# Expert stage moved one body earlier, with scatter, gather, combine and code schedules retimed to match

A Trainium2 kernel in raw Bass, reviewed for correctness before it was run.

## The reference

~~~python
import numpy as np
import jax
import jax.numpy as jnp
def _softmax(x, axis=-1):
    return jax.nn.softmax(x, axis=axis)
def _gelu(x):
    return jax.nn.gelu(x, approximate=True)
def _silu(x):
    return jax.nn.silu(x)
def _sigmoid(x):
    return jax.nn.sigmoid(x)
def _layernorm(x, axis=-1, eps=1e-05):
    m = jnp.mean(x, axis=axis, keepdims=True)
    v = jnp.var(x, axis=axis, keepdims=True)
    return (x - m) / jnp.sqrt(v + eps)
def _scatter_add(tgt, idx, src, axis=0):
    return tgt.at[idx].add(src)
def _segment_sum(src, seg, n):
    return jax.ops.segment_sum(src, seg, n)
kernel_name = 'mk_conv_attn_hybrid_d2_conv_nchw256_r4_57004c'
def setup_inputs(seed: int=0):
    np.random.seed(seed)
    _w = jnp.asarray
    def _rec_inputs():
        import jax
        import jax.numpy as jnp
        _gk = jax.random.key(seed)
        x = -0.0002023 + 1 * jax.random.normal(jax.random.fold_in(_gk, 1), (8, 64, 56, 56), jnp.float32)
        return x
    x = _rec_inputs()
    def _L0_conv_setup():
        import jax, jax.numpy as jnp
        import numpy as np
        KH, KW = (3, 3)
        PAD = 1
        STRIDE = 1
        IN_CH, OUT_CH = (64, 64)
        SPARSITY = 0.9
        key = jax.random.key(seed)
        kx, kw, km = jax.random.split(key, 3)
        x = jax.random.normal(kx, (8, IN_CH, 56, 56), dtype=jnp.float32)
        in_feats = IN_CH * KH * KW
        w_dense = jax.random.normal(kw, (OUT_CH, in_feats), dtype=jnp.float32) * 0.05
        mask = (jax.random.uniform(km, (OUT_CH, in_feats)) > SPARSITY).astype(jnp.float32)
        weight = w_dense * mask
        return {'x': x, 'weight': weight}
    _L0_conv_all = _L0_conv_setup()
    _L0_conv_in = {k: v for k, v in _L0_conv_all.items() if k in ('weight',)}
    del _L0_conv_all
    def _L1_attn_setup():
        import jax, jax.numpy as jnp
        import numpy as np
        B, S, D = (4, 1024, 64)
        key = jax.random.key(seed)
        ks = jax.random.split(key, 7)
        s = 1.0 / np.sqrt(D)
        return {'x': jax.random.normal(ks[0], (B, S, D), dtype=jnp.float32), 'Wq': jax.random.normal(ks[1], (D, D), dtype=jnp.float32) * s, 'bq': jax.random.normal(ks[2], (D,), dtype=jnp.float32) * s, 'Wk': jax.random.normal(ks[3], (D, D), dtype=jnp.float32) * s, 'bk': jax.random.normal(ks[4], (D,), dtype=jnp.float32) * s, 'Wv': jax.random.normal(ks[5], (D, D), dtype=jnp.float32) * s, 'bv': jax.random.normal(ks[6], (D,), dtype=jnp.float32) * s}
    _L1_attn_all = _L1_attn_setup()
    _L1_attn_in = {k: v for k, v in _L1_attn_all.items() if k in ('Wq', 'bq', 'Wk', 'bk', 'Wv', 'bv')}
    del _L1_attn_all
    def _L1_ffn_setup():
        import jax, jax.numpy as jnp
        import numpy as np
        D_MODEL = 64
        N_EXPERTS = 16
        HIDDEN = 128
        SCALE = 0.02
        key = jax.random.key(seed)
        ks = jax.random.split(key, 5)
        x = jax.random.normal(ks[0], (4, 2048, D_MODEL), dtype=jnp.float32)
        gate_w = jax.random.normal(ks[1], (D_MODEL, N_EXPERTS), dtype=jnp.float32) * SCALE
        gate_b = jnp.zeros((N_EXPERTS,), dtype=jnp.float32)
        w1 = jax.random.normal(ks[2], (N_EXPERTS, D_MODEL, HIDDEN), dtype=jnp.float32) * SCALE
        w2 = jax.random.normal(ks[3], (N_EXPERTS, D_MODEL, HIDDEN), dtype=jnp.float32) * SCALE
        w3 = jax.random.normal(ks[4], (N_EXPERTS, HIDDEN, D_MODEL), dtype=jnp.float32) * SCALE
        return {'x': x, 'gate_w': gate_w, 'gate_b': gate_b, 'w1': w1, 'w2': w2, 'w3': w3}
    _L1_ffn_all = _L1_ffn_setup()
    _L1_ffn_in = {k: v for k, v in _L1_ffn_all.items() if k in ('gate_w', 'gate_b', 'w1', 'w2', 'w3')}
    del _L1_ffn_all
    return {'x': x, 'L0_conv_weight': _L0_conv_in['weight'], 'L1_attn_Wq': _L1_attn_in['Wq'], 'L1_attn_bq': _L1_attn_in['bq'], 'L1_attn_Wk': _L1_attn_in['Wk'], 'L1_attn_bk': _L1_attn_in['bk'], 'L1_attn_Wv': _L1_attn_in['Wv'], 'L1_attn_bv': _L1_attn_in['bv'], 'L1_ffn_gate_w': _L1_ffn_in['gate_w'], 'L1_ffn_gate_b': _L1_ffn_in['gate_b'], 'L1_ffn_w1': _L1_ffn_in['w1'], 'L1_ffn_w2': _L1_ffn_in['w2'], 'L1_ffn_w3': _L1_ffn_in['w3']}
def reference(x, L0_conv_weight, L1_attn_Wq, L1_attn_bq, L1_attn_Wk, L1_attn_bk, L1_attn_Wv, L1_attn_bv, L1_ffn_gate_w, L1_ffn_gate_b, L1_ffn_w1, L1_ffn_w2, L1_ffn_w3):
    import jax
    import jax.numpy as jnp
    def _L0_conv_ref(x, weight):
        import jax, jax.numpy as jnp
        import numpy as np
        KH, KW = (3, 3)
        PAD = 1
        STRIDE = 1
        IN_CH, OUT_CH = (64, 64)
        SPARSITY = 0.9
        patches = jax.lax.conv_general_dilated_patches(x, filter_shape=(KH, KW), window_strides=(STRIDE, STRIDE), padding=((PAD, PAD), (PAD, PAD)))
        B, F, Ho, Wo = patches.shape
        out = jnp.einsum('of,bfp->bop', weight, patches.reshape(B, F, Ho * Wo))
        return out.reshape(B, weight.shape[0], Ho, Wo)
    def _L1_attn_ref(x, Wq, bq, Wk, bk, Wv, bv):
        import jax, jax.numpy as jnp
        import numpy as np
        B, S, D = (4, 1024, 64)
        q = jnp.einsum('bsd,ed->bse', x, Wq) + bq
        k = jnp.einsum('bsd,ed->bse', x, Wk) + bk
        v = jnp.einsum('bsd,ed->bse', x, Wv) + bv
        scale = 1.0 / jnp.sqrt(jnp.float32(x.shape[-1]))
        scores = jnp.einsum('bqd,bkd->bqk', q, k) * scale
        attn = jax.nn.softmax(scores, axis=-1)
        return jnp.einsum('bqk,bkd->bqd', attn, v)
    def _L1_ffn_ref(x, gate_w, gate_b, w1, w2, w3):
        import jax, jax.numpy as jnp
        import numpy as np
        D_MODEL = 64
        N_EXPERTS = 16
        HIDDEN = 128
        SCALE = 0.02
        n_experts = w1.shape[0]
        logits = jnp.einsum('bsd,de->bse', x, gate_w) + gate_b
        probs = jax.nn.softmax(logits, axis=-1)
        top_probs, top_idx = jax.lax.top_k(probs, 2)
        top_probs = top_probs / jnp.sum(top_probs, axis=-1, keepdims=True)
        dispatch = jnp.sum(jax.nn.one_hot(top_idx, n_experts, dtype=x.dtype) * top_probs[..., None], axis=-2)
        h1 = jnp.einsum('bsd,edh->bseh', x, w1)
        h2 = jnp.einsum('bsd,edh->bseh', x, w2)
        hidden = jax.nn.silu(h1) * h2
        expert_out = jnp.einsum('bseh,eho->bseo', hidden, w3)
        return jnp.einsum('bseo,bse->bso', expert_out, dispatch)
    def _gn(v, G=32, eps=1e-05):
        B_, C_, H_, W_ = v.shape
        g = v.reshape(B_, G, C_ // G, H_, W_)
        m = jnp.mean(g, axis=(2, 3, 4), keepdims=True)
        s = jnp.var(g, axis=(2, 3, 4), keepdims=True)
        return ((g - m) / jnp.sqrt(s + eps)).reshape(v.shape)
    def _ln_c(v, eps=1e-06):
        m = jnp.mean(v, axis=1, keepdims=True)
        s = jnp.var(v, axis=1, keepdims=True)
        return (v - m) / jnp.sqrt(s + eps)
    def _ln_t(v, eps=1e-05):
        m = jnp.mean(v, axis=-1, keepdims=True)
        s = jnp.var(v, axis=-1, keepdims=True)
        return (v - m) / jnp.sqrt(s + eps)
    def _to_tokens(v):
        B_, C_, H_, W_ = v.shape
        return v.reshape(B_, C_, H_ * W_).transpose(0, 2, 1)
    def _from_tokens(t, like):
        B_, C_, H_, W_ = like.shape
        return t.transpose(0, 2, 1).reshape(B_, C_, H_, W_)
    x = x + _L0_conv_ref(_gn(x), L0_conv_weight)
    t = _to_tokens(x)
    t = t + _L1_attn_ref(_ln_t(t), L1_attn_Wq, L1_attn_bq, L1_attn_Wk, L1_attn_bk, L1_attn_Wv, L1_attn_bv)
    t = t + _L1_ffn_ref(_ln_t(t), L1_ffn_gate_w, L1_ffn_gate_b, L1_ffn_w1, L1_ffn_w2, L1_ffn_w3)
    x = _from_tokens(t, x)
    return x
_drawn_inputs = setup_inputs
def setup_inputs(seed=0):
    import zlib
    import numpy as np
    out = dict(_drawn_inputs(seed))
    spreads = {'L1_ffn_gate_b': (0.0, 0.8)}
    factors = {'L1_attn_bq': 3.664,
     'L1_attn_bk': 8.0,
     'L1_ffn_gate_w': 8.0,
     'L1_ffn_w1': 8.0,
     'L1_ffn_w2': 8.0,
     'L1_ffn_w3': 8.0}
    for name, (base, spread) in spreads.items():
        noise = np.random.default_rng([zlib.crc32(name.encode()), seed]).standard_normal(out[name].shape)
        drawn = base * np.exp(spread * noise) if base else spread * noise
        out[name] = jnp.asarray(drawn.astype(out[name].dtype))
    for name, factor in factors.items():
        out[name] = (out[name] * factor).astype(out[name].dtype)
    return out
~~~

## The kernel before

This version passed the check below.

Parts that the change does not touch are left out, as marked.

~~~python
import concourse.bass as bass
from concourse import mybir
from contextlib import ExitStack
f32 = mybir.dt.float32
f32r = mybir.dt.float32r
i32 = mybir.dt.int32
u32 = mybir.dt.uint32
ALU = mybir.AluOpType
ACT = mybir.ActivationFunctionType
AX = mybir.AxisListType
BATCHES, CHANNELS, SIDE = 8, 64, 56
TOKENS = SIDE * SIDE
ROWS = 8
CHUNK = ROWS * SIDE
CHUNKS = TOKENS // CHUNK
ALL = BATCHES * CHUNKS
TILE = 112
PER = CHUNK // TILE
TILES = TOKENS // TILE
PAD = SIDE + 2
TAPS = 9
KERNEL = 3
EXPERTS, HIDDEN, TOP = 16, 128, 2
SLOTS = 128
SORTED_MOST = TOP * TOKENS // SLOTS + EXPERTS - 1
SLICE = -(-SORTED_MOST // CHUNKS)
PAIRS = SLICE // 2
SORTED_TILES = SLICE * CHUNKS
DIGIT = EXPERTS.bit_length() - 1
FX_PARTS = ((0, 3), (3, PAIRS))
FIRST_PART = 4
def most_tiles(chunks):
    return -(-TOP * chunks * CHUNK // SLOTS) + EXPERTS - 1
class Group:
    def __init__(self, image, first, chunks, tile, size):
        self.image, self.first, self.chunks, self.tile, self.size = image, first, chunks, tile, size
        self.end = CHUNKS * image + first + chunks
        self.pairs = -(-most_tiles(chunks) // 2)
        self.slices = [min(size, self.pairs - k) for k in range(0, self.pairs, size)]
        self.part = slice(first * PER, (first + chunks) * PER)
        self.tiles = chunks * PER
        self.routed_at, self.room = self.end, tile + 2 * self.pairs
LONE_PAIRS = 4
GROUPS = [Group(image, 0, CHUNKS, 0, PAIRS) for image in range(BATCHES - 1)]
GROUPS.append(Group(BATCHES - 1, 0, FIRST_PART, 0, LONE_PAIRS))
GROUPS.append(Group(BATCHES - 1, FIRST_PART, CHUNKS - FIRST_PART, 2 * GROUPS[-1].pairs, LONE_PAIRS))
GROUP_SLICES = [(g, k, pairs) for g, group in enumerate(GROUPS) for k, pairs in enumerate(group.slices)]
SLICES = len(GROUP_SLICES)
SLICES_BEFORE = [sum(len(group.slices) for group in GROUPS[:g]) for g in range(len(GROUPS) + 1)]
LONE, DOUBLE = SLICES_BEFORE[BATCHES - 1], SLICES_BEFORE[BATCHES - 2]
SORTED_ROOM = [max(group.tile + 2 * group.pairs for group in GROUPS if group.image % 2 == p) for p in range(2)]
assert SORTED_MOST == most_tiles(CHUNKS)
def group_of(m):
    return next(g for g, group in enumerate(GROUPS) if m < group.end)
def fx_buffer(e):
    return (e - DOUBLE) % 2 if e >= DOUBLE else 0
def fx_loads(e, part):
    return sum(1 for k in range(e + 1) if fx_buffer(k) == fx_buffer(e) and GROUP_SLICES[k][2] > FX_PARTS[part][0])
OCOLS = CHANNELS + 1
XN2S = CHUNKS + 1
GN_EPS, LN_EPS = 1e-5, 1e-5
ONE = 1
ROWS_MOVED = 16 * TOP * PER
assert SLICE % 2 == 0 and TOKENS % CHUNK == 0
LAG = {"pre": -CHUNKS, "post": 1, "experts": CHUNKS + 4}
SCATTERED_TO = (0, 0, 9, 19, PER * CHUNKS)
COMBINES = {4: ((1, 0),), 5: ((0, 1), (1, 2)), 6: ((0, 3), (1, 4)), 8: ((0, 5), (1, 6))}
COMBINES_LAST = {4: ((1, 0),), 5: ((0, 1), (1, 2)), 6: ((0, 3), (1, 4)), 7: ((0, 5),), 8: ((0, 6),)}
GATHERS = {4: (0, 1), 5: (2, 3), 6: (4, 5), 7: (6,)}
NORM2_AT, NORM1_AT, RSTD_AT = 7, 11, 14
MOVES_AT = {4: (13, 16, 19, 22), 8: (1, 4, 8, 12, 15, 17, 19, 21), 9: (1, 4, 8, 11, 13, 15, 17, 19, 21),
            10: (0, 2, 4, 8, 12, 14, 16, 18, 20, 22)}
MOVES_AT_STORED = (4, 8, 12, 14, 16, 18, 20, 22)
COMBINE_AT, COMBINED_AT = (0, 18, 21), (2, 21, 23)
LATE = ALL + 5
LATE_CHUNK = ALL - 2 * CHUNKS
TURN = LONE + LAG["experts"]
EXPERTS_END = SLICES + LAG["experts"]
CODES_AT = {CHUNKS * (g + 1) + 3: g for g in range(BATCHES - 1)}
CODES_AT.update({GROUPS[-2].routed_at + 1: BATCHES - 1, TURN: BATCHES})
SCATTERS_LAST = {GROUPS[-2].routed_at + 1: (0, 1), GROUPS[-2].routed_at + 2: (2, 3), ALL: (4, 5, 6)}
LAST = LATE + 2 * CHUNKS - 1
STEPS = [(0, "pre", "normed"), (1, "pre", "conv"), (2, "pre", "convolved"), (3, "pre", "tokens"),
         (4, "post", "attended"), (4, "post", "residual"), (6, "post", "norm2a"), (7, "post", "norm2b"), (8, "post", "apply2"),
         (9, "stats", "stats"), (10, "post", "turned2"), (10, "pre", "norm1a"), (11, "post", "gate"), (11, "pre", "norm1b"),
         (12, "post", "logits"), (13, "stats", "mean"), (13, "stats", "deviation"), (14, "stats", "variance"), (14, "stats", "scale"),
         (14, "pre", "apply1"), (15, "post", "picked"), (16, "pre", "turned"), (16, "post", "compared"), (16, "post", "gate_exp"),
         (17, "post", "gates")]
EXPERT_STEPS = sorted(
    (3 + 4 * g + at, order, name, g) for g in range(PAIRS) for at, order, name in
    ((0, 1, "fx"), (1, 3, "hidden"), (2, 4, "gated"), (4, 0, "turn"), (min(6, 21 - 4 * g), 5, "down")))
QUERIES, QUERIES_LOW = 4, 3
TOKS = CHUNKS + 2
KEYS = slice(1, CHANNELS)
MAX_TO, MAX_TO_FEW = 22, 21
ASK_AT = 7
GROUP = 4
Z_AFTER = 2
PROBS = 7
KEY_TILES = -(-TOKENS // 128)
COMBINE_AT_LAST, COMBINED_AT_LAST = (KEY_TILES, KEY_TILES + 3), (KEY_TILES + 2, KEY_TILES + 5)
GIVING = TILES - KEY_TILES
OWN = PER - GIVING
GIVEN = 128 - TILE
FILLED = GIVING * TILE // GIVEN
LAST_GROUP = KEY_TILES // GROUP * GROUP - GROUP
assert 0 < GIVING < PER and FILLED <= KEY_TILES - OWN
WIDE = 128
FULL = CHUNK // WIDE
BOTH = FULL * CHUNKS
def passes(n):
    return BOTH + CHUNKS * (n % CHUNKS % 2 == 0)
def passes_before(n):
    return sum(passes(k) for k in range(n))
def early(n):
    return (4, 1, 5, 1, 5, 1, 5)[n % CHUNKS] if 2 <= n < ALL else 0
def maximum_of(n, m):
    if n == 0:
        return divmod(m, FULL + 1)
    many = FULL * (CHUNKS - 1)
    if m < many or passes(n) == BOTH:
        return m // FULL, m % FULL
    return (m - many, FULL) if m < many + CHUNKS - 1 else (CHUNKS - 1, m - many - CHUNKS + 1)
def queries_of(n, j):
    c = n % CHUNKS
    first = c % QUERIES * CHUNK + j * WIDE + (CHUNK - FULL * WIDE) * (c % 2)
    return slice(first, first + (CHUNK - FULL * WIDE if c == CHUNKS - 1 and j == FULL else WIDE))
def wait_apart(engine, sem, value):
    engine.wait_ge(sem, value)
    engine.nop(nofuse=True)
def moved(count, parity):
    return (count + 1 - parity) // 2 * ROWS_MOVED
class Link:
    def __init__(self, engine, sem, start):
        self.engine, self.sem, self.start, self.count = engine, sem, start, 0
    def __call__(self, instruction, apart=False):
        instruction.then_inc(self.sem, 1)
        self.count += 1
        (wait_apart if apart else type(self.engine).wait_ge)(self.engine, self.sem, ONE + self.start + self.count)
class At:
    def __init__(self, u, c):
        self.u, self.c, self.static = u, c, isinstance(c, int)
        self.n = CHUNKS * u + c
        self.attends = 0 <= u < BATCHES
        self.beside = self.n < ALL
        self.ahead = self.attends and not (u == BATCHES - 1 and self.static and c == CHUNKS - 1)
        self.asks = self.attends and self.n + 2 < ALL
        self.routes = next((g for g, group in enumerate(GROUPS) if group.routed_at == self.n), None)
        self.ask_at = ASK_AT
        self.max_to = MAX_TO_FEW if passes(self.n + 1) == BOTH else MAX_TO
        self.next_u = u + 1 if self.static and c == CHUNKS - 1 else u
        self.next_c = 0 if self.static and c == CHUNKS - 1 else c + 1
    def index(self, stage):
        return min(max(self.n - LAG[stage], 0), SLICES if stage == "experts" else ALL)
    def active(self, stage):
        if stage == "stats":
            return 0 <= self.u + 2 < BATCHES
        return 0 <= self.n - LAG[stage] < (SLICES if stage == "experts" else ALL)
    def scatters(self):
        if self.n in SCATTERS_LAST:
            first = CHUNKS * (BATCHES - 1)
            return [(first + c, j) for c in SCATTERS_LAST[self.n] for j in range(PER)]
        if not 0 <= self.u - 1 < BATCHES - 1 or self.c + 1 >= len(SCATTERED_TO):
            return []
        return [(CHUNKS * (self.u - 1) + tile // PER, tile % PER)
                for tile in range(SCATTERED_TO[self.c], SCATTERED_TO[self.c + 1])]
    def gathers(self):
        if self.n >= ALL:
            return [k for _, k in At(*divmod(self.n + 1, CHUNKS)).combines()]
        return [CHUNKS * image + c for image, place in ((self.u - 3, self.c + CHUNKS), (self.u - 2, self.c))
                if 0 <= image < BATCHES - 2 for c in GATHERS.get(place, ())]
    def combines(self):
        if self.n >= LATE:
            return [(2, ALL - 2 * CHUNKS + self.n - LATE)] if self.n <= LAST else []
        for image, place in ((self.u - 3, self.c + CHUNKS), (self.u - 2, self.c)):
            table = COMBINES_LAST if image == BATCHES - 3 else COMBINES
            if place in table and 0 <= image < BATCHES - 2:
                return [(slot, CHUNKS * image + c) for slot, c in table[place]]
        return []
    def combine_at(self, place):
        return COMBINE_AT_LAST[place] if self.n == ALL else COMBINE_AT[place]
    def combined_at(self, place):
        return COMBINED_AT_LAST[place] if self.n == ALL else COMBINED_AT[place]
    def steps(self):
        return 2 * KEY_TILES if self.n == ALL else KEY_TILES
    def moves(self):
        out = [("scatter", m, j) for m, j in self.scatters()]
        back = [("gather", k, j) for k in self.gathers() for j in range(PER)]
        return [move for two in zip(back, out) for move in two] if len(back) == len(out) else back + out
    def moves_at(self):
        many = len(self.moves())
        if self.c == 4 and many == 2 * PER:
            return MOVES_AT_STORED
        return MOVES_AT[many] if many in MOVES_AT else [i * (KEY_TILES - 1) // many for i in range(many)]
    def stores(self):
        if self.attends:
            return [self] if self.active("experts") else []
        if self.n >= EXPERTS_END:
            return []
        ends = self.n in (TURN - 1, EXPERTS_END - 1)
        first = self.n if self.n in (ALL, TURN) else self.n - 1
        return [At(*divmod(n, CHUNKS)) for n in range(first, self.n + ends) if ALL <= n < EXPERTS_END]
    def combined_before(self):
        return sum(len(At(*divmod(n, CHUNKS)).combines()) for n in range(self.n))
    def batch(self, stage):
        return GROUPS[self.group()].image if stage == "experts" else (self.n - LAG[stage]) // CHUNKS
    def group(self):
        return GROUP_SLICES[self.index("experts")][0]
    def slice_tile(self):
        return GROUPS[self.group()].tile + GROUP_SLICES[self.index("experts")][1] * 2 * GROUPS[self.group()].size
    def pair_count(self):
        return GROUP_SLICES[self.index("experts")][2]
    def pairs_before(self):
        return sum(pairs for _, _, pairs in GROUP_SLICES[:self.index("experts")])
    def chunk(self, stage):
        if stage == "experts":
            return GROUP_SLICES[self.index("experts")][1]
        return self.index(stage) - CHUNKS * self.batch(stage)
def alone_pairs(at):
    bodies = range(ALL, TURN) if at.n < TURN else range(TURN, EXPERTS_END)
    return [(mine, pair) for mine in (At(*divmod(n, CHUNKS)) for n in bodies) for pair in range(mine.pair_count())]
def expert_steps(at):
    if at.beside:
        return [(i, name, at, pair) for i, _, name, pair in EXPERT_STEPS
                if at.active("experts") and pair < at.pair_count()]
    if not at.active("experts"):
        return []
    steps, pairs = [], alone_pairs(at)
    here = [k for k, (mine, _) in enumerate(pairs) if mine.n == at.n]
    if here[-1] == len(pairs) - 1:
        here += [len(pairs) + k for k in range(3)]
    for place, k in enumerate(here):
        for name, behind in (("fx", 0), ("hidden", 1), ("gated", 1), ("down", 3), ("turn", 2)):
            if 0 <= k - behind < len(pairs):
                steps.append((at.steps() - KEY_TILES + 1 + 4 * place, name) + pairs[k - behind])
    return steps
def iterations(body):
    for n in range(LAST + 1):
        body(At(*divmod(n, CHUNKS)))
FIRST = At(-2, CHUNKS - 1)
LEADS = [At(-1, c) for c in range(CHUNKS)]
ZEROS_AT = (1, 2, 3, 4)
ZEROS = [(p, c) for p in range(2) for c in range(-(-SORTED_ROOM[p] // SLICE))]
def build(nc, x, conv_w, wq, bq, wk, bk, wv, bv, gate_w, gate_b, w1, w2, w3, out):
    def scratch(name, shape):
        return nc.dram_tensor(name, shape, f32, kind="Internal").ap()
    sorted_x = [scratch(f"sorted_x{p}", (SORTED_ROOM[p] * SLOTS, 2 * CHANNELS)) for p in range(2)]
    sorted_y = [scratch(f"sorted_y{p}", (SORTED_ROOM[p] * SLOTS, CHANNELS)) for p in range(2)]
    kept = scratch("kept", (ALL, TILE, PER * CHANNELS))
    x_v = x.rearrange("b c h w -> b c (h w)")
    out_v = out.rearrange("b c h w -> b c (h w)")
    ctx = ExitStack()
    with ctx:
        def sb(name, shape, dt=f32):
            return ctx.enter_context(nc.sbuf_tensor(name, shape, dt))
        def pb(name, shape, dt=f32):
            return ctx.enter_context(nc.psum_tensor(name, shape, dt))
        ident = sb("ident", [128, 128])
        pair_mean = sb("pair_mean", [128, 128])
        before = sb("before", [TILE, TILE])
        ones = sb("ones", [TILE, TILE])
        minus_half = sb("minus_half", [128, PER])
        expert_i = sb("expert_i", [TILE, EXPERTS], i32)
        expert_f = sb("expert_f", [TILE, EXPERTS])
        tile_i = sb("tile_i", [TILE, SORTED_TILES], i32)
        tile_f = sb("tile_f", [TILE, SORTED_TILES])
        not_first = {n: sb(f"not_first{n}", [TILE, EXPERTS * n]) for n in sorted({group.tiles for group in GROUPS})}
        raw_w = sb("raw_w", [128, TAPS * CHANNELS])
        raw_a = sb("raw_a", [CHANNELS, 3, CHANNELS])
        wT = sb("wT", [128, 2, KERNEL, CHANNELS])
        wq_a = sb("wq_a", [CHANNELS, 2, CHANNELS])
        wk_a = sb("wk_a", [CHANNELS, 2, CHANNELS])
        wv_a = sb("wv_a", [CHANNELS, 2, CHANNELS])
        qk_hi = sb("qk_hi", [128, 128], f32r)
        qk_lo = sb("qk_lo", [128, 128], f32r)
        w_out = sb("w_out", [128, OCOLS])
        w12 = [sb(f"w12_{part}", [128, EXPERTS, 2 * HIDDEN], f32r) for part in ("hi", "lo")]
        w3s = sb("w3s", [HIDDEN, EXPERTS, CHANNELS])
        gate_s = sb("gate_s", [128, EXPERTS])
# ... lines 280 to 353 left out
        started = ctx.enter_context(nc.semaphore("started"))
# ... lines 355 to 366 left out
        s = {n: ctx.enter_context(nc.semaphore(n)) for n in names}
# ... lines 368 to 391 left out
        def _(sp):
# ... lines 393 to 419 left out
            def load_slice(at, part):
# ... lines 421 to 431 left out
                if e > DOUBLE:
                    wait_apart(sp, s["s_done"], ONE + (BATCHES - 1) * CHUNKS * KEY_TILES)
                    if e > DOUBLE + 1:
                        wait_apart(sp, s["fx_t_done"], ONE + at.pairs_before())
# ... lines 436 to 454 left out
            def give(at):
                wait_apart(sp, s["xn_ready"], ONE + at.index("pre") + 1)
                for q in range(TILE // GIVEN):
                    sp.dma_start(v_s[at.batch("pre") % 2][TILE:128, q:FILLED:TILE // GIVEN, :],
                                 v_give[q * GIVEN:(q + 1) * GIVEN, :, :]).then_inc(s["given"], 16)
            def store_experts(at):
# ... lines 461 to 471 left out
            def body(at, following=None):
                if at.active("stats"):
                    load_stats(at)
                for _, k in at.combines():
# ... lines 476 to 479 left out
                    sp.dma_start(tc[k % 2][:].rearrange("p a c -> p (a c)"),
                                 kept[bass.ds(k, 1)].rearrange("a p c -> (a p) c")).then_inc(s[f"tc_in{k % 2}"], 16)
                if at.active("post"):
                    r = at.index("post")
                    wait_apart(sp, s["o_used"], ONE + r + 1)
                    sp.dma_start(kept[bass.ds(r, 1)].rearrange("a p c -> (a p) c"),
                                 t_now[:].rearrange("p a c -> p (a c)")).then_inc(s["t_out_dma"], 16)
                if at.active("pre") and following is not None:
                    b, c = following
                    load_halo(b, c, at.index("pre") + 2)
                if at.active("pre") and at.c == CHUNKS - 1:
                    give(at)
                if 0 <= at.n < EXPERTS // 2:
                    load_expert_weights(at.n)
                early = at.combines() if at.n == ALL else []
                for place, k in early:
                    store_out(k)
                if at.n >= ALL:
                    load_slice(at, 0)
                    load_slice(at, 1)
                if not at.attends:
                    store_experts(at)
                if at.n < ALL:
                    load_slice(at, 0)
                for place, k in at.combines():
                    if place == 0 and not early:
                        store_out(k)
                if at.n < ALL:
                    load_slice(at, 1)
                for place, k in at.combines():
# ... lines 510 to 518 left out
            for at, nxt in zip(LEADS, LEADS[1:] + [At(0, 0)]):
                after = At(*divmod(nxt.n + 1, CHUNKS))
                load_halo(after.u + 1, after.c, at.index("pre") + 2)
                if nxt.u < 0:
                    load_stats(nxt)
            give(LEADS[-1])
            for n in range(LAST + 1):
                at, nxt = [At(*divmod(m, CHUNKS)) for m in (n, n + 2)]
                body(at, (nxt.u + 1, nxt.c) if nxt.u + 1 < BATCHES else None)
            sp.wait_ge(s["stored"], ONE + 16 * ALL)
        @block.gpsimd
        def _(pool):
# ... lines 531 to 615 left out
            def norm1(at):
                wait_apart(pool, s["ln_link"], ONE + (at.index("pre") + 1) * 6)
                g.tensor_tensor(ln_s[:, 3, :], ln_s[:, 2, :], minus_half[0:TILE, :], ALU.pow).then_inc(s["ln_rstd"], 1)
            def norm2(at):
                wait_apart(pool, s["ln2_link"], ONE + (at.index("post") + 1) * 6)
                g.tensor_tensor(ln2_s[:, 3, :], ln2_s[:, 2, :], minus_half[0:TILE, :], ALU.pow).then_inc(s["r_rstd"], 1)
            def group_rstd(b):
                wait_apart(pool, s["gn_var_ready"], ONE + b + 1)
                g.tensor_tensor(gn_rstd[:], gn_var[:], minus_half[:, 0:1], ALU.pow).then_inc(s["gn_rstd_ready"], 1)
            def body(at):
                if at.n == CHUNKS:
                    pool.wait_ge(s["zeroed"], 2 * 16 * len(ZEROS))
                events = []
                if at.active("post"):
                    events.append((NORM2_AT if at.attends else -1, 0, "norm2", None, None))
                if at.active("pre"):
                    events.append((NORM1_AT, 0, "norm1", None, None))
                if at.active("stats") and at.c == CHUNKS - 1:
# ... lines 634 to 660 left out
        def _(act):
            a = nc.scalar
            act.wait_ge(started, 1)
            def normed(at):
                n = at.index("pre")
                act.wait_ge(s["gn_scale_ready"], ONE + at.batch("pre") + 1)
                act.wait_ge(s[f"xh_in{n % 2}"], ONE + (n // 2 + 1) * 64)
                act.wait_ge(s["conv_done"], ONE + n)
# ... lines 669 to 674 left out
            def tokens(at):
                n = at.index("pre")
                if n >= TOKS:
                    act.wait_ge(s["o_used"], ONE + n - TOKS + 1)
# ... lines 679 to 682 left out
            def turned(at):
                n = at.index("pre")
                act.wait_ge(s["xt_done"], ONE + n + 1)
                for first, last, to in keys_of(at.batch("pre") % 2, at.c):
                    done = a.activation(to, ps_y[:, first:last].rearrange("p (t k) -> p t k", k=to.shape[2]), ACT.Copy)
                done.then_inc(s["k_ready"], 1)
            def turned2(at):
                r = at.index("post")
                act.wait_ge(s["r_t_done"], ONE + r + 1)
                act.wait_ge(s["logit_done"], ONE + r)
                a.activation(xn2T[:], ps_y[:, 0:CHUNK], ACT.Copy).then_inc(s["r_t_ready"], 1)
            def gate_exp(at):
                r = at.index("post")
                act.wait_ge(s["gate_d_ready"], ONE + r + 1)
                act.wait_ge(s["gate_ready"], ONE + r)
                a.activation(gate_e[:], gate_d[:], ACT.Exp).then_inc(s["gate_e_ready"], 1)
            def combined(k):
# ... lines 700 to 702 left out
                if k >= LATE_CHUNK:
                    wait_apart(act, s["out_ready"], ONE + k + 1)
                    act.dma_start(out_v[k // CHUNKS, :, cols(k % CHUNKS)], out_s[:]).then_inc(s["stored"], 16)
                    if k + 2 < ALL:
                        wait_apart(act, s["c_ready"], ONE + k + 1)
                        act.dma_start(tc[k % 2][:].rearrange("p a c -> p (a c)"),
# ... lines 709 to 742 left out
            def body(at):
                experts = expert_steps(at)
                for i in range(at.steps()):
                    if at.attends:
                        act.wait_ge(s["s_done"], ONE + at.n * KEY_TILES + (i + 1))
                        a.activation(prob[(at.n * KEY_TILES + i) % PROBS][:], ps_s[(at.n * KEY_TILES + i) % 2][:, 0:CHUNK], ACT.Exp).then_inc(s["p_ready"], 1)
                    if i == Z_AFTER and at.active("post"):
                        act.wait_ge(s["pv_done"], ONE + (at.index("post") + 1) * KEY_TILES)
                        act.wait_ge(s["outp_done"], ONE + at.index("post"))
                        a.activation(z_s[:], ps_o[:, 0:CHUNK], ACT.Copy).then_inc(s["z_ready"], 1)
                    for step, stage, name in STEPS:
# ... lines 754 to 778 left out
        def _(dve):
# ... lines 780 to 829 left out
            def border(at):
                n = at.index("pre")
                if at.c in (0, CHUNKS - 1):
                    dve.wait_ge(s["conv_done"], ONE + n)
                    edge = xg[0:64, 0:1, :] if at.c == 0 else xg[64:128, ROWS:ROWS + 1, :]
                    v.memset(edge, 0.0).then_inc(s["border_ready"], 1)
            def conv(at):
                n = at.index("pre")
                dve.wait_ge(s["conv_done"], ONE + n + 1)
                dve.wait_ge(s["tt_done"], ONE + n)
                v.tensor_tensor(x_conv[:], ps_z[:, 0:CHUNK // 2], x_now[:, n % 2, :], ALU.add)\
                    .then_inc(s["xconv_ready"], 1)
            def norm1a(at):
                n = at.index("pre")
                dve.wait_ge(s["tok_ready"], ONE + n + 1)
                centre(Link(dve, s["ln_link"], n * 6), tok[:, tokens_of(n), :], ln_c, ln_s)
            def norm1b(at):
                spread(Link(dve, s["ln_link"], at.index("pre") * 6 + 3), ln_c, ln_s)
            def apply1(at):
                n, p = at.index("pre"), at.batch("pre") % 2
                link = Link(dve, s["xn_link"], n * 2)
                dve.wait_ge(s["ln_rstd"], ONE + n + 1)
                if at.c < CHUNKS - 1:
                    parts = [(slice(0, PER), v_s[p][0:TILE, tiles(at.c), KEYS])]
                else:
                    parts = [(slice(0, OWN), v_s[p][0:TILE, KEY_TILES - OWN:KEY_TILES, KEYS]),
                             (slice(OWN, PER), v_give[:, :, KEYS])]
                    dve.wait_ge(s["given"], ONE + at.batch("pre") * (TILE // GIVEN) * 16)
                for here, token in parts:
                    last = v.tensor_tensor(token, ln_c[:, here, KEYS], ln_s[:, 3, here].unsqueeze(2)
# ... lines 860 to 890 left out
            def attended(at):
                r = at.index("post")
                dve.wait_ge(s["outp_done"], ONE + r + 1)
                dve.wait_ge(s["t_out_dma"], ONE + r * 16)
# ... lines 895 to 903 left out
            def norm2a(at):
                r = at.index("post")
                dve.wait_ge(s["o_used"], ONE + r + 1)
                centre(Link(dve, s["ln2_link"], r * 6), t_now[:], ln2_c, ln2_s)
            def norm2b(at):
                spread(Link(dve, s["ln2_link"], at.index("post") * 6 + 3), ln2_c, ln2_s)
            def apply2(at):
                r = at.index("post")
                if r >= XN2S:
                    dve.wait_ge(s[f"scattered{(r - XN2S) % 2}"], ((r - XN2S) // 2 + 1) * ROWS_MOVED)
# ... lines 914 to 920 left out
            def logits(at):
                r = at.index("post")
                dve.wait_ge(s["logit_done"], ONE + r + 1)
                link = Link(dve, s["r_link"], r * 4)
# ... lines 925 to 931 left out
            def picked(at):
                link = Link(dve, s["r_link"], at.index("post") * 4 + 1)
                for j in range(PER):
                    last = v.max_index(top8_i[:, j, :], top8[:, j, :], logit[:, j, :])
                v.tensor_tensor(gate_d[:], top8[:, :, 1], top8[:, :, 0], ALU.subtract).then_inc(s["gate_d_ready"], 1)
                link(last)
            def compared(at):
                here, link = tiles(at.chunk("post")), Link(dve, s["r_link"], at.index("post") * 4 + 2)
                link(v.tensor_copy(top_f[:], top8_i[:, :, 0:TOP]))
                for m, pick in enumerate((pick1, pick2)):
# ... lines 942 to 945 left out
            def gates_of(at):
                r, b, here = at.index("post"), at.batch("post"), tiles(at.chunk("post"))
                link = Link(dve, s["gates_link"], r * 2)
                dve.wait_ge(s["gate_e_ready"], ONE + r + 1)
# ... lines 950 to 1039 left out
            def body(at):
                b, coded = at.routes, CODES_AT.get(at.n)
                routes = b is not None
                codes_at = {4: 0, 5: 1, 9: 2, 13: 3, 17: 4} if coded is not None else {}
# ... lines 1044 to 1132 left out
        def _(pe):
# ... lines 1134 to 1196 left out
            def conv(at):
                n = at.index("pre")
                bank_z.take(("xconv_ready", n + 1))
                pe.wait_ge(s["xg_ready"], ONE + n + 1)
# ... lines 1201 to 1209 left out
            def tokens(at):
                n = at.index("pre")
                bank_y.take(("tok_ready", n + 1))
                wait_apart(pe, s["xconv_ready"], ONE + n + 1)
# ... lines 1214 to 1216 left out
            def turned(at):
                n = at.index("pre")
                bank_y.take(("k_ready", n + 1))
                pe.wait_ge(s["xn_ready"], ONE + n + 1)
# ... lines 1221 to 1232 left out
            def attended(at):
                r = at.index("post")
                bank_y.take(("o_used", r + 1))
                pe.wait_ge(s["z_ready"], ONE + r + 1)
# ... lines 1237 to 1240 left out
            def turned2(at):
                r = at.index("post")
                bank_y.take(("r_t_ready", r + 1))
                wait_apart(pe, s["r_xn_ready"], ONE + r + 1)
# ... lines 1245 to 1247 left out
            def gate(at):
                r = at.index("post")
                bank_y.take(("logit_used", r + 1))
                for j in range(PER):
# ... lines 1252 to 1340 left out
            def body(at):
                pre, post = (at.index(n) for n in ("pre", "post"))
                if at.n <= ALL:
                    bank_x.readers = [("ht_ready", at.pairs_before())]
                    bank_z.readers = [("fy_ready", at.pairs_before()), ("xconv_ready", pre)]
                if at.n == ALL:
                    for bank in bank_h:
                        bank.readers = [("p_ready", ALL * KEY_TILES)]
                    for bank in (bank_turn, bank_down):
                        bank.readers = [("max_red", passes_before(ALL))]
                bank_y.readers = [] if at.attends and at.c else \
                    [("k_ready", pre), ("logit_used", post), ("out_ready", at.combined_before()),
                     ("rank_ready", sum(group.routed_at < at.n for group in GROUPS)),
                     ("gn_var_ready", min(max(at.u + 2, 0), BATCHES))]
                routes = at.routes is not None
                maxima_at = max_passes(at) if at.ahead else ()
                experts = expert_steps(at)
                for i in range(at.steps()):
# ... lines 1359 to 1364 left out
                    if i % 2 == 1 and 0 <= first < LAST_GROUP and at.attends:
                        weigh(at.n, at.u, first)
                    if i == 1 and at.active("post"):
                        weigh(at.index("post"), at.batch("post"), LAST_GROUP)
                    if i % 2 == 1 and at.beside and at.active("experts") and i // 4 < at.pair_count():
                        weights_of(at, i // 4, i % 4 // 2)
# ... lines 1371 to 1440 left out
INPUTS = ["x", "L0_conv_weight", "L1_attn_Wq", "L1_attn_bq", "L1_attn_Wk", "L1_attn_bk", "L1_attn_Wv", "L1_attn_bv",
          "L1_ffn_gate_w", "L1_ffn_gate_b", "L1_ffn_w1", "L1_ffn_w2", "L1_ffn_w3"]
def kernel(**inputs):
# ... lines 1444 to 1448 left out
    for name in INPUTS:
        a = np.ascontiguousarray(inputs[name])
        arrays[f"in_{name}"] = a
        args.append(nc.dram_tensor(f"in_{name}", a.shape, mybir.dt.from_np(a.dtype), kind="ExternalInput").ap())
    args.append(nc.dram_tensor("out_x", (BATCHES, CHANNELS, SIDE, SIDE), f32, kind="ExternalOutput").ap())
# ... lines 1454 to 1456 left out
~~~

## The change

The expert stage trails the attention loop by `LAG["experts"]` bodies, and this version cuts that lag from 11 to 10 so that the tail after the last attention body is one body shorter. To make room, all 28 token tiles of an image are scattered in two bodies instead of three, and the expert codes are built one body sooner. Gathers and combines also start one body sooner and are packed into four consecutive bodies of one image. That removes the special schedule of the last overlapped image. `LATE`, `TURN`, `EXPERTS_END` and `LAST` follow.

~~~diff
--- before.py
+++ after.py
@@ -61,23 +61,23 @@
 GN_EPS, LN_EPS = 1e-5, 1e-5
 ONE = 1
 ROWS_MOVED = 16 * TOP * PER
 assert SLICE % 2 == 0 and TOKENS % CHUNK == 0
-LAG = {"pre": -CHUNKS, "post": 1, "experts": CHUNKS + 4}
-SCATTERED_TO = (0, 0, 9, 19, PER * CHUNKS)
-COMBINES = {4: ((1, 0),), 5: ((0, 1), (1, 2)), 6: ((0, 3), (1, 4)), 8: ((0, 5), (1, 6))}
-COMBINES_LAST = {4: ((1, 0),), 5: ((0, 1), (1, 2)), 6: ((0, 3), (1, 4)), 7: ((0, 5),), 8: ((0, 6),)}
-GATHERS = {4: (0, 1), 5: (2, 3), 6: (4, 5), 7: (6,)}
+LAG = {"pre": -CHUNKS, "post": 1, "experts": CHUNKS + 3}
+SCATTERED_TO = (0, 0, 14, PER * CHUNKS)
+COMBINES = {3: ((1, 0),), 4: ((0, 1), (1, 2)), 5: ((0, 3), (1, 4)), 6: ((0, 5), (1, 6))}
+COMBINES_LAST = COMBINES
+GATHERS = {3: (0, 1), 4: (2, 3), 5: (4, 5), 6: (6,)}
 NORM2_AT, NORM1_AT, RSTD_AT = 7, 11, 14
 MOVES_AT = {4: (13, 16, 19, 22), 8: (1, 4, 8, 12, 15, 17, 19, 21), 9: (1, 4, 8, 11, 13, 15, 17, 19, 21),
             10: (0, 2, 4, 8, 12, 14, 16, 18, 20, 22)}
 MOVES_AT_STORED = (4, 8, 12, 14, 16, 18, 20, 22)
 COMBINE_AT, COMBINED_AT = (0, 18, 21), (2, 21, 23)
-LATE = ALL + 5
+LATE = ALL + 4
 LATE_CHUNK = ALL - 2 * CHUNKS
 TURN = LONE + LAG["experts"]
 EXPERTS_END = SLICES + LAG["experts"]
-CODES_AT = {CHUNKS * (g + 1) + 3: g for g in range(BATCHES - 1)}
+CODES_AT = {CHUNKS * (g + 1) + 2: g for g in range(BATCHES - 1)}
 CODES_AT.update({GROUPS[-2].routed_at + 1: BATCHES - 1, TURN: BATCHES})
 SCATTERS_LAST = {GROUPS[-2].routed_at + 1: (0, 1), GROUPS[-2].routed_at + 2: (2, 3), ALL: (4, 5, 6)}
 LAST = LATE + 2 * CHUNKS - 1
 STEPS = [(0, "pre", "normed"), (1, "pre", "conv"), (2, "pre", "convolved"), (3, "pre", "tokens"),
~~~

## The check

The check is the build for the chip, then a run in the instruction-level simulator with its race detector on. The run must end, and the outputs must be finite and agree with the reference within bounds. The ways it can end:

A. it passes
B. a data race: two accesses to the same memory (SBUF, PSUM or DRAM) that nothing orders, a PSUM bank conflict among them
C. a semaphore race: a wait that different increments can meet, or an increment or clear that is not ordered with a wait and can change what the wait sees
D. deadlock or hang: instructions wait on each other for ever, whether the build finds the cycle, the simulator stops, or the run times out
E. NaN or inf turns up in an output or on the way
F. wrong values: finite, but they differ from the reference by more than the check allows
G. a read of memory that was never written or still holds another tile's data, or an access out of bounds
H. the build refuses the kernel: no space, an operand or instruction that the hardware rules do not allow, or a check of the builder such as low-precision accumulation
I. the chip stops the program with an error

## The review, before the run

The change edits tables only, so the question is whether every consumer still runs behind its producer and whether the semaphore formulas still count correctly. The constants are `PER` = 4, `CHUNKS` = 7, `KEY_TILES` = 25, `ALL` = 56, `LONE` = 49, `DOUBLE` = 42 and `SLICES` = 60.

**Scatter to slice load.** Image g is routed at n = 7g+7. `SCATTERED_TO` sends tiles 0..13 at 7g+8 and 14..27 at 7g+9. Its first slice now runs at 7g+10. `fx` sits at i = 3, before the `o_used` that SP needs first, so the slice must be loaded in body 7g+9. SP then waits there for scatters of the same body, which is the relation the old tables had at 7g+10. Pool does not need that SP load to advance, so no cycle forms.

**xn2 reuse.** `apply2` for r waits for chunk r-8. Chunk 7g is scattered at 7g+8 and needed at 7g+9. Chunk 7g+3 straddles both scatter bodies and is needed at 7g+12. Safe.

**Codes.** They are built at 7g+9 and first used at 7g+10. The last slice of image g-1 also runs at 7g+9. Both relations match the old ones.

**Stores, gathers, combines.** Slices of image b run at 7b+10..7b+16, and gathers run at 7b+17..7b+20. Each chunk's gather comes no later than its combine. With two gather buffers, chunk c's gather follows the combine of c-2. Combines still go in rising k, so the `out_ready` and `c_ready` counts hold. Image b+2 stores into the same `sorted_y` from 7b+24, after the last gather.

**Chunk 6, the doubtful place.** Its gather and its slot-1 combine now share body c = 6. `MOVES_AT[4]` puts the four moves at 13, 16, 19 and 22, while `COMBINE_AT[1]` is 18. Pool appears to use these numbers only to sort events. It would then issue the first move after `norm1`, pass `group_rstd` (which needs DVE's step 14), and issue the rest. DVE at 18 merely waits. If moves were paced by score steps, a stuck DVE could stall PE before step 22 and hang. The visible part of the Pool body shows no pacing.

**First gather body.** c = 3 now takes `MOVES_AT[8]`, starting at 1, while `MOVES_AT_STORED` still keys on c = 4. Pool may sit on the store from body c = 2. That store needs nothing from body c = 3, so this costs time only.

**bank_y.** `bank_y.readers = []` in attending bodies with c nonzero relies on order across bodies. Slot 1 at c = 3 followed by slot 0 at c = 4 has the old c = 5 to c = 6 shape. The step from c = 6 to c = 0 uses the full list with `combined_before()`. Body 53 now holds a slot-0 combine beside routing, at i = 0..2, well before the gates at 17 that routing needs.

**Double-buffered fx.** Slice 43 loads at n = 52 instead of 53. Its explicit wait, `ONE + (BATCHES - 1) * CHUNKS * KEY_TILES`, covers scores through body 48. `pairs_before()` still names the slice two back.

**Tail.** `TURN` = 59, `EXPERTS_END` = 70, `LATE` = 60, `LAST` = 73. `stores()` gives [], [56], [57, 58], [], [59] and so on up to [68, 69] at n = 69: each slice once, none missed. Chunk 42 is gathered at 59 after the stores of body 58. Chunk 49 is gathered at 66 after body 65 stores slice 54. Chunk 53 is gathered at 70 after body 69. Bodies 60..73 combine exactly chunks 42..55. No combine remains at `ALL`, so `early` is empty.

**Start.** Expert weights load in bodies 0..7 and are first used at 10. The split code is not shown and loses one body of slack.

**Numerics, shapes and dtypes.** No arithmetic, shape or dtype changes.

Least trusted: the chunk-6 gather against its combine in body c = 6.

Chances: A 0.76, B 0.06, C 0.03, D 0.09, E 0.01, F 0.02, G 0.01, H 0.01, I 0.01.

Forecast: A.

## The result

The version deadlocked.

~~~text
DeadlockException: Deadlock detected!
simulate(): machine quiescent with 17 timeline(s) still parked — deadlock:
  core 0 I-18230: parked on SemWait { wait: SyncWait { sync_type: semaphore, id: 204, ant_name: Some("gathered0"), wait_mode: sem_ge_imm, wait_value: Some(512), wait_reg: None }, receive_overhead_ns: 11 }
  core 0 I-3338: parked on SemWait { wait: SyncWait { sync_type: semaphore, id: 156, ant_name: Some("s_done"), wait_mode: sem_ge_imm, wait_value: Some(524), wait_reg: None }, receive_overhead_ns: 8 }
  core 0 I-33475: parked on DeviceAcquire { device: Engine { engine: PE, component: WAIT_STAGE }, role: OTHER, parts: DeviceParts { mask: 65535, mode: 0 } }
  core 0 I-33475: parked on SemWait { wait: SyncWait { sync_type: semaphore, id: 152, ant_name: Some("max_red"), wait_mode: sem_ge_imm, wait_value: Some(552), wait_reg: None }, receive_overhead_ns: 29 }
  core 0 I-33476: parked on DeviceAcquire { device: Engine { engine: PE, component: WAIT_STAGE }, role: OTHER, parts: DeviceParts { mask: 65535, mode: 0 } }
  core 0 I-33478: parked on DeviceAcquire { device: Engine { engine: PE, component: WAIT_STAGE }, role: OTHER, parts: DeviceParts { mask: 65535, mode: 0 } }
  core 0 I-33480: parked on DeviceAcquire { device: Engine { engine: PE, component: WAIT_STAGE }, role: OTHER, parts: DeviceParts { mask: 65535, mode: 0 } }
  core 0 I-33482: parked on DeviceAcquire { device: Engine { engine: PE, component: WAIT_STAGE }, role: OTHER, parts: DeviceParts { mask: 65535, mode: 0 } }
  core 0 I-692: parked on SemWait { wait: SyncWait { sync_type: semaphore, id: 211, ant_name: Some("out_ready"), wait_mode: sem_ge_imm, wait_value: Some(8), wait_reg: None }, receive_overhead_ns: 0 }
  core 0 I-9459: parked on SemWait { wait: SyncWait { sync_type: semaphore, id: 210, ant_name: Some("c_t_done"), wait_mode: sem_ge_imm, wait_value: Some(8), wait_reg: None }, receive_overhead_ns: 4 }
  Core 0: PE waits for DVE, DVE waits for PL, PL waits for PE.
  Core 0: PE is stuck at I-33475 (Matmult, kernel.py:1153): max_red (Sem152) is 551 and must be >= 552. DVE I-18239 (TensorReduce, kernel.py:878) would add 1, but comes 6 instructions after I-18230, where DVE is stuck; 849 more instructions would add to it.
  Core 0: DVE is stuck at I-18230 (EventSemaphore, just before kernel.py:1029): gathered0 (Sem204) is 480 and must be >= 512. PL I-3341 (DMACopy, kernel.py:607) would add 16, but comes 2 instructions after I-3338, where PL is stuck; 193 more instructions would add to it.
[cut]
~~~

## The repair

A later version passed the same check. Against the failing version:

~~~diff
--- before.py
+++ after.py
@@ -57,25 +57,25 @@
 def fx_loads(e, part):
     return sum(1 for k in range(e + 1) if fx_buffer(k) == fx_buffer(e) and GROUP_SLICES[k][2] > FX_PARTS[part][0])
 OCOLS = CHANNELS + 1
 XN2S = CHUNKS + 1
 GN_EPS, LN_EPS = 1e-5, 1e-5
 ONE = 1
 ROWS_MOVED = 16 * TOP * PER
 assert SLICE % 2 == 0 and TOKENS % CHUNK == 0
 LAG = {"pre": -CHUNKS, "post": 1, "experts": CHUNKS + 3}
-SCATTERED_TO = (0, 0, 14, PER * CHUNKS)
-COMBINES = {3: ((1, 0),), 4: ((0, 1), (1, 2)), 5: ((0, 3), (1, 4)), 6: ((0, 5), (1, 6))}
+SCATTERED_TO = (0, 0, 16, PER * CHUNKS)
+COMBINES = {3: ((1, 0),), 4: ((0, 1), (1, 2)), 5: ((0, 3), (1, 4)), 6: ((0, 5),), 7: ((0, 6),)}
 COMBINES_LAST = COMBINES
 GATHERS = {3: (0, 1), 4: (2, 3), 5: (4, 5), 6: (6,)}
 NORM2_AT, NORM1_AT, RSTD_AT = 7, 11, 14
 MOVES_AT = {4: (13, 16, 19, 22), 8: (1, 4, 8, 12, 15, 17, 19, 21), 9: (1, 4, 8, 11, 13, 15, 17, 19, 21),
-            10: (0, 2, 4, 8, 12, 14, 16, 18, 20, 22)}
+            12: (0, 1, 3, 4, 6, 7, 9, 10, 12, 14, 16, 18), 16: (1, 2, 4, 5, 7, 8, 10, 11, 13, 14, 16, 17, 19, 20, 22, 23)}
 MOVES_AT_STORED = (4, 8, 12, 14, 16, 18, 20, 22)
 COMBINE_AT, COMBINED_AT = (0, 18, 21), (2, 21, 23)
 LATE = ALL + 4
 LATE_CHUNK = ALL - 2 * CHUNKS
 TURN = LONE + LAG["experts"]
 EXPERTS_END = SLICES + LAG["experts"]
 CODES_AT = {CHUNKS * (g + 1) + 2: g for g in range(BATCHES - 1)}
 CODES_AT.update({GROUPS[-2].routed_at + 1: BATCHES - 1, TURN: BATCHES})
 SCATTERS_LAST = {GROUPS[-2].routed_at + 1: (0, 1), GROUPS[-2].routed_at + 2: (2, 3), ALL: (4, 5, 6)}
@@ -183,19 +183,19 @@
         return COMBINED_AT_LAST[place] if self.n == ALL else COMBINED_AT[place]
     def steps(self):
         return 2 * KEY_TILES if self.n == ALL else KEY_TILES
     def moves(self):
         out = [("scatter", m, j) for m, j in self.scatters()]
         back = [("gather", k, j) for k in self.gathers() for j in range(PER)]
         return [move for two in zip(back, out) for move in two] if len(back) == len(out) else back + out
     def moves_at(self):
         many = len(self.moves())
-        if self.c == 4 and many == 2 * PER:
+        if self.c == 3 and many == 2 * PER:
             return MOVES_AT_STORED
         return MOVES_AT[many] if many in MOVES_AT else [i * (KEY_TILES - 1) // many for i in range(many)]
     def stores(self):
         if self.attends:
             return [self] if self.active("experts") else []
         if self.n >= EXPERTS_END:
             return []
         ends = self.n in (TURN - 1, EXPERTS_END - 1)
         first = self.n if self.n in (ALL, TURN) else self.n - 1
~~~

## Which parts matter

Each of these was run through the same check:

- only the part of the repair at lines 66 to 67 (from `SCATTERED_TO = (0, 0, 14, PER * CHUNKS)`) of the failing version: passed the check
- only the part of the repair at lines 72 to 72 (from `10: (0, 2, 4, 8, 12, 14, 16, 18, 20, 22)}`) of the failing version: deadlocked, as before
- only the part of the repair at lines 192 to 192 (from `if self.c == 4 and many == 2 * PER:`) of the failing version: deadlocked, as before

## Why

The fault is the new `COMBINES` entry `6: ((0, 5), (1, 6))` together with `GATHERS = {..., 6: (6,)}`. It puts the slot-1 combine of an image's chunk 6 in the same body as that chunk's gather, and the gather ends too late for it.

**Which body.** `ROWS_MOVED` is 16·2·4 = 128. DVE's `gathered0` wait of 512 is 4·128, the fourth even chunk, which is chunk 6. `out_ready` ≥ 8 is `ONE + k + 1` with k = 6. Chunk 6 is gathered at u = 2, c = 6, so n = 20. Pool's `s_done` wait of 524 is `ONE` + 20·25 + 23 in the form the ACT body uses, which is score step 22 of body 20.

**Which move.** `SCATTERED_TO` has four entries and 20 is not in `SCATTERS_LAST`, so body 20 has no scatters. `moves()` returns only the four gather moves, and `MOVES_AT[4]` places them at 13, 16, 19 and 22. `gathered0` stands at 480 = 384 + 96. At 32 per move, three moves have landed and one is missing. Pool is parked on the wait before the move at 22.

**The cycle, in code order:**
- On DVE, I-18230 is the wait for chunk 6's gather, which `COMBINE_AT[1]` places at step 18. The reduction I-18239 stands 6 instructions behind it.
- On Pool, the wait I-3338 stands before I-3341, one of the DMAs that would raise `gathered0`.
- On PE, the Matmult I-33475 waits for `max_red` ≥ 552. `passes_before(21)` is 525, so with the count starting at `ONE`, and if passes are counted in chunk order, 25 of chunk 21's 28 reductions are done and PE needs the 26th.

DVE cannot reach that reduction until Pool gathers. Pool will not gather until step 22's score is done. The tool says Pool waits for PE, so that score lies behind the stuck Matmult. This is the printed "PE waits for DVE, DVE waits for PL, PL waits for PE".

**Why the old tables worked.** Their slot-1 combines either had the chunk's four moves early in the same body (4, 8, 12, 14 from `MOVES_AT_STORED`, 1, 4, 8, 12 from `MOVES_AT[8]`, or 0, 3, 6, 9 in bodies 54 and 55, whose 16 moves are spread evenly) or came a body later, as chunk 6's did: gathered at place 7, combined at place 8. Of the other new same-body combines, places 3 and 5 take `MOVES_AT[8]`, whose first four moves end at 12 (in body 54, with 16 moves, chunk 4's end at 9), and place 4 takes `MOVES_AT_STORED`, whose first four end at 14.

**The repair.** The part at lines 66 to 67 passed alone, so it holds the cure. Its `COMBINES` change, `6: ((0, 5),), 7: ((0, 6),)`, moves chunk 6 to slot 0 of the next body. DVE then finishes body 20's reductions before it waits for that gather. PE can reach step 22 and Pool can issue the last move. The cycle is gone, not hidden from the check.

The same part changes `SCATTERED_TO` from 14 to 16, and no run separates the two. By the arithmetic it is not involved: it only shifts scatters between c = 1 and c = 2, and body 20 has none. That split is not run.

The `MOVES_AT` entries for 12 and 16 and the test `self.c == 3` each left the deadlock in place alone, and neither is needed to pass. They set the spacing of the moves in bodies with 12 or 16 of them and in the first gather body.

**Not settled.** The Pool line that makes each move wait on a score is left out, so the pacing is read from the parked wait. That the DVE wait stands at step 18 is inferred from `COMBINE_AT`. Keeping chunk 6 in body 6 with four earlier moves might also work; that is not run.

## On a chip

The chip would hang too: the cycle comes from the program order of three engines and their semaphore waits, not from a rule of the checker. The Trainium skill's page "Debugging Trainium Hangs" names unsatisfiable semaphore waits as a cause of kernel hangs; the kernel was not run on a chip.

## The review in hindsight

The review found the right place and even the mechanism: "If moves were paced by score steps, a stuck DVE could stall PE before step 22 and hang." It called the chunk-6 gather its least trusted place, yet gave D only 0.09 and forecast A.

The step that went wrong is "Pool appears to use these numbers only to sort events." It was supported only by "The visible part of the Pool body shows no pacing", although the rest of that body is left out. What is not printed cannot close a suspicion.

The printed tables pointed the other way. In the version before, each slot-1 combine at step 18 of its own gather body had its chunk's four moves at 4, 8, 12, 14, at 1, 4, 8, 12 or, in bodies 54 and 55, at 0, 3, 6, 9. `MOVES_AT_STORED` was still spread up to step 22, and chunk 6, whose four moves run to 22, was combined a body later. Such tables make sense if the numbers are real score steps. The new row is the only same-body pairing whose last gather step, 22, exceeds its combine step, 18. That comparison needed no hidden line.

The claim that the move at 13 would be followed by the rest without PE is refuted by Pool's wait for `s_done` ≥ 524.

## What to carry to other kernels

When a producer and its consumer are moved into the same body of a hand-scheduled loop, compare the producer's last step with the consumer's step number, for every row of the table. If the producer is paced by a third engine, a consumer that waits first can stop that engine and close a cycle. A suspicion about how an engine is paced stays open until a line shows it; step tables that worked before are evidence of the rule they kept.
